# A change to a kernel

A Trainium2 kernel in raw Bass. Each change is traced through the code before it is run; then its result is given, and at the end why.

## The inputs

From the reference program:

~~~python
kernel_name = 'mk_macaron_d1_jaxref_r4_d4a4eb'
~~~

The reference program's inputs, by name, type and shape:

~~~text
L0_attn_x: float32 [2, 2048, 256]
L0_attn_norm_w: float32 [256]
L0_attn_W_in: float32 [1024, 256]
L0_attn_conv_w: float32 [512, 1, 4]
L0_attn_conv_b: float32 [512]
L0_attn_W_dt: float32 [512, 512]
L0_attn_b_dt: float32 [512]
L0_attn_W_B: float32 [16, 512]
L0_attn_W_C: float32 [16, 512]
L0_attn_A_log: float32 [512, 16]
L0_attn_D_param: float32 [512]
L0_attn_W_out: float32 [256, 512]
L0_attn_residual_scale: float32 []
L0_ffn_w1: float32 [1024, 256]
L0_ffn_b1: float32 [1024]
L0_ffn_w2: float32 [256, 1024]
L0_ffn_b2: float32 [256]
~~~

## The kernel

This version passes the check below. Parts that the changes do not touch are left out, as marked.

~~~python
import math
from collections import namedtuple
from contextlib import ExitStack
import concourse.bass as bass
from concourse import mybir
F32 = mybir.dt.float32
F32R = mybir.dt.float32r
ALU = mybir.AluOpType
ACT = mybir.ActivationFunctionType
AX = mybir.AxisListType
P = 128
B, L, D = 2, 2048, 256
E = 512
N = 16
H = 1024
TAPS = 4
KD, KE, KH = D // P, E // P, H // P
TT = 256
TILES = L // TT
G = B * TT // P
COLS = B * TT
S = 10
W = S + 1
ROWS = KE * B * N
# ... lines 25 to 38 left out
Pre = namedtuple("Pre", """sync gpsimd tensor scalar vector dt_u store_last stored order turn_of
    ring_done ring_read sg_out xc_out r_out u_out dt_out bc_out u_ready r_ready x1_ready t2_done t3_done conv_steps xc_ready
    zT_ready yT_ready dt_place""")
def pre_stage(nc, dram, w, areas, banks, sem):
    own, first, second, spare = areas
    RING, GF, XT = 4, 4, 3
    LAST = TILES - 1
# ... lines 46 to 56 left out
    yT = first.put("yT", [P, KD, COLS])
    x1 = first.put("x1", [P, G, D])
    r = spare.put("r", [P, G, D])
    zn = spare.put("zn", [P, G, D])
    xbuf = second.put("xbuf", [P, KE, B, TAPS - 1 + TT])
    cv = second.put("cv", [P, KE, COLS])
    win = second.put("win", [P, KD, 2 * E])
    zT = second.put("zT", [P, KD, COLS])
    wdt = second.put("wdt", [P, KE, E])
    sg = second.put("sg", [P, KE, COLS])
    xc = second.put("xc", [P, 2, KE, COLS])
    v = second.put("v", [P, KE, COLS])
    dt_place = second.offset
    dt = second.put("dt", [P, KE, COLS])
    u = second.put("u", [P, KE, COLS])
    bcs = second.put("bcs", [P, P])
    wbc = own.put("wbc", [P, KE, 2 * N])
    convw = own.put("convw", [P, KE, TAPS])
    convb = own.put("convb", [P, KE])
    bdt = own.put("bdt", [P, KE])
    normw = own.put("normw", [P, KD])
    dtbias = own.put("dtbias", [P, 1])
    warm = own.put("warm", [P, 1])
    vz, rz, s1, s2 = (own.put(f"ln2_{n}", [P, G]) for n in ("vz", "rz", "s1", "s2"))
    ln1 = Rows(own, sem, "ln1")
    ln2 = Rows(own, sem, "ln2")
    raw1 = sg[:].rearrange("p a c -> p (a c)").rearrange("p (k h) -> p k h", k=KD)
    raw2 = xc[:, 0].rearrange("p a (c d) -> p (a c) d", d=D)
    w1n = u[:].rearrange("p a (c d) -> p (a c) d", d=D)
    w2n = dt[:].rearrange("p a c -> p (a c)").rearrange("p (k h) -> p k h", k=KD)
    pad = cv
    raw1_in, raw2_in, w1n_in, w2n_in, b_in, p_in, padded = (
        sem(n) for n in ("raw1_in", "raw2_in", "w1n_in", "w2n_in", "b_in", "p_in", "padded"))
    filled, consts, set_up, pad_zero, halo_done = (
        sem(n) for n in ("filled", "consts", "set_up", "pad_zero", "halo_done"))
    signs, sums, means, warmed = (sem(n) for n in ("signs", "sums", "means", "warmed"))
    xn_ready, t1_done, hi_ready, lo_ready = (sem(n) for n in ("xn_ready", "t1_done", "hi_ready", "lo_ready"))
    ring_done, ring_read = sem("ring_done"), sem("ring_read")
    split_hi, split_lo = sem("split_hi"), sem("split_lo")
    dn_done, yT_ready, t2_done, x1_ready = (sem(n) for n in ("dn_done", "yT_ready", "t2_done", "x1_ready"))
    ln2_steps, rz_ready, r_ready, zn_ready = (sem(n) for n in ("ln2_steps", "rz_ready", "r_ready", "zn_ready"))
    vz_ready = sem("vz_ready")
    t3_done, zT_ready, conv_steps, xc_ready = (sem(n) for n in ("t3_done", "zT_ready", "conv_steps", "xc_ready"))
    th_ready, dt_ready, u_ready = sem("th_ready"), sem("dt_ready"), sem("u_ready")
    r_out, sg_out, bc_out, dt_out, u_out = (sem(n) for n in ("r_out", "sg_out", "bc_out", "dt_out", "u_out"))
    x_in = [sem(f"x_in{q}") for q in range(XT)]
    xc_out = [sem(f"xc_out{q}") for q in range(2)]
    order = [("up", i, m) for i in range(2) for m in range(KH)]
    for i in range(TILES):
        if i >= 1:
            order.append(("bc", i - 1, 0))
        order += [("x", i, m) for m in range(KE)]
        if i >= 1:
            order.append(("bt", i - 1, 0))
        if 1 <= i < LAST:
            order += [("up", i + 1, m) for m in range(KH)]
        order += [("gate", i, m) for m in range(KE)]
        order += [("dt", i, m) for m in range(KE)]
    order += [("bc", TILES - 1, 0), ("bt", TILES - 1, 0)]
    use = {what: n for n, what in enumerate(order)}
    CONV = KE * TAPS
    def steps(i):
        return bass.ds(i * TT, TT)
# ... lines 120 to 125 stand in the diff
        sp.wait_ge(u_ready, i + 1)
        store(sp, "u", u[:], u_out, i)
    def store_last(sp, k):
        name, tile, ready, done = ("dt", dt, dt_ready, dt_out) if k < KE else ("u", u, u_ready, u_out)
        c = k % KE
        sp.wait_ge(ready, LAST + 1)
        sp.dma_start(dram[name][:, c * B:(c + 1) * B, steps(LAST)],
# ... lines 133 to 143 stand in the diff
        dve.tensor_tensor(u[:], dt[:], xc[:, i % 2], ALU.mult).then_inc(u_ready, 1)
    def sync(sp, scan, post):
        def load_x(i, *batches):
            if i >= XT:
                sp.wait_ge(x1_ready, i - XT + 1)
            for b in batches:
                sp.dma_start(xt[i % XT][:, 2 * b:2 * b + 2, :],
                             dram["x"][b, steps(i), :].rearrange("(h p) d -> p h d", p=P)
                             ).then_inc(x_in[i % XT], 16)
        def store_r(i):
            sp.wait_ge(r_ready, G * (i + 1))
            for b in range(B):
                sp.dma_start(dram["r"][b, steps(i), :].rearrange("(h p) d -> p h d", p=P),
                             r[:, 2 * b:2 * b + 2, :]).then_inc(r_out, 16)
        def store_bc(i):
            sp.wait_ge(ring_read, use["bc", i, 0] + 1)
            for q in range(G):
                t = i * TT + q % 2 * P
                sp.dma_start(dram["bc"][:, q // 2, t:t + P], bcs[q * 2 * N:(q + 1) * 2 * N, :]).then_inc(bc_out, 16)
        load_x(0, 0)
        sp.dma_start(raw1[:, 0], dram["w1T"][0:P]).then_inc(raw1_in, 16)
        sp.dma_start(w1n[:, 0:4], dram["w1"][0:H // 2].rearrange("(m p) k -> p m k", p=P)).then_inc(w1n_in, 16)
        load_x(1, 0, 1)
        sp.dma_start(w.b1[:], dram["b1"]).then_inc(b_in, 16)
        sp.dma_start(raw2, dram["w2T"].rearrange("(k p) d -> p k d", p=P)).then_inc(raw2_in, 16)
        sp.dma_start(w.b2[:], dram["b2"]).then_inc(b_in, 16)
        sp.dma_start(w2n, dram["w2"].rearrange("(k p) h -> p k h", p=P)).then_inc(w2n_in, 16)
        for dst, src in ((win[:], dram["winT"].rearrange("(k p) m -> p k m", p=P)),
                         (convw[:], dram["convw"]), (convb[:], dram["convb"]),
                         (normw[:], dram["normw"]), (bdt[:], dram["bdt"]),
                         (wdt[:], dram["wdtT"].rearrange("(k p) m -> p k m", p=P)),
                         (wbc[:], dram["wbcT"].rearrange("(k p) m -> p k m", p=P))):
            sp.dma_start(dst, src).then_inc(p_in, 16)
        load_x(2, 0, 1)
        sp.wait_ge(pad_zero, 1)
        n = LP - L
        zero = pad[:].rearrange("p a c -> p (a c)")[:, 0:KE * B * n].rearrange("p (a c) -> p a c", c=n)
        sp.dma_start(dram["dt"][:, :, L:LP], zero).then_inc(padded, 16)
        sp.dma_start(dram["u"][:, :, L:LP], zero).then_inc(padded, 16)
        sp.dma_start(dram["bc"][:, :, L:LP], zero[0:2 * N, 0:B, :]).then_inc(padded, 16)
        for b in range(B):
            sp.dma_start(dram["ub"][b, L:L + S].rearrange("t v x -> (t v) x"),
                         pad[0:S * SPLITS].rearrange("p a c -> p (a c)")[:, 0:ROW]).then_inc(padded, 16)
        store_r(0)
        for i in range(TILES):
            if i + XT < TILES:
                load_x(i + XT, 0, 1)
            if i >= 1:
                store_bc(i - 1)
            if i in (6, 7):
                scan.load_piece(sp, i - 5)
                for half in range(2):
                    scan.store_piece(sp, i - 6, half)
            if i >= 2:
# ... lines 198 to 215 stand in the diff
                sp.wait_ge(padded, 80)
                scan.load_first(sp)
        store_bc(LAST)
    def gpsimd(pool, scan):
        pool.memset(w.ident[:], 0.0).then_inc(filled, 1)
        pool.memset(w.mhalf[:], -0.5).then_inc(filled, 1)
        pool.wait_ge(filled, 2)
        pool.affine_select(out=w.ident[:], in_=w.ident[:], compare_op=ALU.not_equal, fill=1.0,
                           base=0, pattern=[[-1, P]], channel_multiplier=1).then_inc(consts, 1)
        def rstd1(i):
            pool.wait_ge(ln1.var_ready, i + 1)
            if i >= 1:
                pool.wait_ge(xn_ready, G * i)
            pool.tensor_tensor(ln1.rs[:], ln1.ve[:], w.mhalf[:], ALU.pow).then_inc(ln1.rstd_ready, 1)
        def norm2(i):
            pool.wait_ge(vz_ready, i + 1)
            if i >= 1:
                pool.wait_ge(zn_ready, G * i)
            pool.tensor_tensor(rz[:], vz[:], w.mhalf[:], ALU.pow).then_inc(rz_ready, 1)
            if i >= 1:
                pool.wait_ge(ln2_steps, 2 * i)
            pool.tensor_tensor(ln2.rs[:], ln2.ve[:], w.mhalf[:], ALU.pow).then_inc(ln2.rstd_ready, 1)
            pool.wait_ge(ln2.rstd_ready, i + 1)
            if i >= 1:
                pool.wait_ge(r_out, 32 * i)
                pool.wait_ge(r_ready, G * i)
            pool.tensor_scalar(s1[:], ln2.rs[:], 1.0, None, ALU.add).then_inc(ln2_steps, 1)
            pool.tensor_tensor(s2[:], ln2.mv[:, :, 0], ln2.rs[:], ALU.mult).then_inc(ln2_steps, 1)
            pool.wait_ge(ln2_steps, 2 * i + 2)
            for k in range(G):
                pool.tensor_scalar(r[:, k, :], x1[:, k, :], s1[:, k:k + 1], s2[:, k:k + 1],
                                   ALU.mult, ALU.subtract).then_inc(r_ready, 1)
        rstd1(0)
        rstd1(1)
        norm2(0)
        for i in range(TILES):
            if i + 2 < TILES:
                rstd1(i + 2)
            if i >= 1:
                scan.spread_b(pool, i - 1, 0, 2)
            if i + 1 < TILES:
                norm2(i + 1)
            if i >= 1:
                scan.spread_b(pool, i - 1, 2, G)
    def tensor(pe, scan):
        def fill(what):
            n = use[what]
            if n >= RING:
                pe.wait_ge(ring_read, n - RING + 1)
            return psR[:, n % RING, :]
        def turn_xn(i):
            pe.wait_ge(xn_ready, G * (i + 1))
            for k in range(KD):
                for q in range(G):
                    mm = pe.transpose(psT[:, k, q * P:(q + 1) * P], xn[:, q, k * P:(k + 1) * P], w.ident[:])
                mm.then_inc(t1_done, 1)
        def up(i):
            pe.wait_ge(hi_ready, KD * (i + 1))
            pe.wait_ge(lo_ready, KD * (i + 1))
            for m in range(KH):
                out = fill(("up", i, m))
                for k in range(KD):
                    for half in range(2):
# ... lines 279 to 316 left out
        def project_dt(i, m0, m1):
            for m in range(m0, m1):
                out = fill(("dt", i, m))
                for k in range(KE):
                    mm = pe.matmul(out, wdt[:, k, m * P:(m + 1) * P], xc[:, i % 2, k, :],
                                   start=(k == 0), stop=(k == KE - 1))
                mm.then_inc(ring_done, 1)
        def project_last():
            for x in range(2):
                pe.wait_ge(xc_ready, 2 * LAST + x + 1)
                for m in range(KE):
                    out = fill(("dt", LAST, m)) if x == 0 else psR[:, use["dt", LAST, m] % RING, :]
                    for k in (2 * x, 2 * x + 1):
                        mm = pe.matmul(out, wdt[:, k, m * P:(m + 1) * P], xc[:, LAST % 2, k, :],
# ... lines 331 to 333 left out
        def project_bc(i):
            out = fill(("bc", i, 0))
            for k in range(KE):
                for q in range(G):
                    mm = pe.matmul(out[q * 2 * N:(q + 1) * 2 * N, 0:P], wbc[:, k, :],
                                   xc[:, i % 2, k, q * P:(q + 1) * P], start=(k == 0), stop=(k == KE - 1),
                                   tile_position=(0, q * 2 * N))
# ... lines 341 to 355 left out
        for i in range(TILES):
# ... lines 357 to 370 left out
            if i < LAST:
                pe.wait_ge(xc_ready, 2 * (i + 1))
# ... lines 373 to 381 left out
    def scalar(act, scan, post):
# ... lines 383 to 414 left out
        def silu_xc(i, *halves):
            for c in halves:
                act.wait_ge(conv_steps, CONV * i + (c + 1) * KE * TAPS // 2)
                if i >= 2 and c == 0:
                    act.wait_ge(xc_out[i % 2], 16 * (i // 2))
                    act.wait_ge(u_ready, i - 1)
                act.activation(xc[:, i % 2, 2 * c:2 * c + 2, :], cv[:, 2 * c:2 * c + 2, :],
                               ACT.Silu).then_inc(xc_ready, 1)
        def silu_gate(i):
            if i >= 1:
                act.wait_ge(sg_out, 16 * i)
            for m in range(KE):
                src = held(("gate", i, m))
                act.activation(sg[:, m, :], src, ACT.Silu).then_inc(ring_read, 1)
# ... lines 429 to 434 left out
        def tanh_v(i):
            act.wait_ge(ring_read, use["dt", i, KE - 1] + 1)
            act.activation(v[:], v[:], ACT.Tanh, scale=SHARP / (DT_HALF + 1e-8),
                           bias=dtbias[:]).then_inc(th_ready, 1)
# ... lines 439 to 446 left out
        def copy_bt(i):
            src = held(("bt", i, 0))
            if i == LAST:
                act.wait_ge(ring_read, use["bt", i, 0])
            scan.copy_bt(act, i, src[:, 0:P].rearrange("p (q n) -> p q n", n=2 * N)[:, :, 0:N], ring_read)
        act.dma_start(xt[0][:, 2:4, :], dram["x"][1, steps(0), :].rearrange("(h p) d -> p h d", p=P)
                      ).then_inc(x_in[0], 16)
        act.dma_start(raw1[:, 1], dram["w1T"][P:2 * P]).then_inc(raw1_in, 16)
        act.dma_start(w1n[:, 4:8], dram["w1"][H // 2:H].rearrange("(m p) k -> p m k", p=P)).then_inc(w1n_in, 16)
        act.wait_ge(raw1_in, 32)
        act.activation(w.s1[:], raw1, ACT.Sign).then_inc(signs, 1)
        act.wait_ge(set_up, 1)
        act.activation(warm[:], dtbias[:], ACT.Gelu).then_inc(warmed, 1)
        high_x(0)
        act.wait_ge(b_in, 32)
        act.wait_ge(means, 1)
        gelus(0, 0, 4)
        act.wait_ge(raw2_in, 16)
        act.activation(w.s2[:], raw2, ACT.Sign).then_inc(signs, 1)
        gelus(0, 4, KH)
        high_x(1)
        act.wait_ge(means, 3)
        scale_y(0, 0)
        scale_y(0, 1)
        gelus(1, 0, KH)
        act.wait_ge(p_in, 16 * 7)
        act.wait_ge(set_up, 1)
        for i in range(TILES):
            copy_z(i)
            if i == LAST:
                scan.tanhs(act, 0, 24, 30)
            if i in (6, 7):
                scan.high_piece(act, i - 6, psD[:, 0], 0, E)
            if i >= 1:
                copy_bc(i - 1)
            if i < LAST:
                copy_x(i, 0, KE)
                if i >= 1:
                    copy_bt(i - 1)
            else:
                for m in range(KE):
                    copy_x(i, m, m + 1)
                    if m < KE - 1:
                        scan.tanhs(act, 0, 30 + 2 * m, 32 + 2 * m)
                copy_bt(i - 1)
                scan.tanhs(act, 0, 36, 41)
            if 1 <= i < LAST:
                gelus(i + 1, 0, KH)
            if i + 2 < TILES:
                high_x(i + 2)
            if i < LAST:
                silu_xc(i, 0, 1)
                silu_gate(i)
                scale_y(i + 1, 0)
            else:
                silu_xc(i, 0)
                silu_gate(i)
                silu_xc(i, 1)
            if i >= 1:
                tanh_v(i - 1)
            if i < LAST:
                scale_y(i + 1, 1)
            if i == 4:
                scan.decay_rates(act)
                post.residual_scale(act)
            if i == LAST - 1:
# ... lines 513 to 527 stand in the diff
            if i >= 1:
                dve.wait_ge(t1_done, KD * i)
            for k in range(G):
                dve.tensor_scalar(xn[:, k, :], xt[i % XT][:, k, :], ln1.mv[:, k, 0:1], ln1.rs[:, k:k + 1],
                                  ALU.subtract, ALU.mult).then_inc(xn_ready, 1)
        def stats1(i):
            dve.wait_ge(x_in[i % XT], 32 * (i // XT + 1))
            if i >= 1:
                dve.wait_ge(xn_ready, G * i)
            ln1.on_dve(dve, xt[i % XT], i, 1e-5)
        def low_x(i):
            for k in range(KD):
                dve.wait_ge(hi_ready, KD * i + k + 1)
                dve.tensor_tensor(xT[:, 1, k, :], psT[:, k, :], xT[:, 0, k, :].bitcast(F32),
                                  ALU.subtract).then_inc(lo_ready, 1)
        def split_g(i, m0, m1):
            if i >= 1 and m0 == 0:
                dve.wait_ge(dn_done, KD * i)
            for m in range(m0, m1):
                dve.wait_ge(ring_read, use["up", i, m] + 1)
                dve.tensor_copy(g[:, 0, m, :], gf[:, m % GF, :]).then_inc(split_hi, 1)
                dve.wait_ge(split_hi, KH * i + m + 1)
                dve.tensor_tensor(g[:, 1, m, :], gf[:, m % GF, :], g[:, 0, m, :].bitcast(F32),
                                  ALU.subtract).then_inc(split_lo, 1)
        def residual(i):
            dve.wait_ge(t2_done, i + 1)
            if i >= 1:
                dve.wait_ge(r_ready, G * i)
                dve.wait_ge(zn_ready, G * i)
            dve.tensor_tensor(x1[:], psN[:], xt[i % XT][:], ALU.add).then_inc(x1_ready, 1)
            dve.wait_ge(x1_ready, i + 1)
            if i >= 1:
                dve.wait_ge(ln2_steps, 2 * i)
                dve.wait_ge(rz_ready, i)
            ln2.on_dve(dve, x1, i, 1e-5)
            dve.tensor_scalar(vz[:], ln2.mv[:, :, 1], 1.0 + 1e-6, 1e-6 * 1e-5, ALU.mult, ALU.add).then_inc(vz_ready, 1)
        def apply2(i):
            dve.wait_ge(rz_ready, i + 1)
            if i >= 1:
                dve.wait_ge(t3_done, KD * i)
            for k in range(G):
                dve.tensor_scalar(zn[:, k, :], x1[:, k, :], ln2.mv[:, k, 0:1], rz[:, k:k + 1],
                                  ALU.subtract, ALU.mult).then_inc(zn_ready, 1)
        def convolve(i, part):
            if i >= 1 and part == 0:
                dve.wait_ge(xc_ready, 2 * i)
            n = CONV * i + part * CONV // 2
            for c0 in (2 * part,):
                for tap in range(TAPS):
                    for c in (c0, c0 + 1):
                        if tap == 0:
                            dve.wait_ge(ring_read, use["x", i, c] + 1)
                        else:
                            dve.wait_ge(conv_steps, n - 1)
                        out = cv[:, c, :].rearrange("p (b t) -> p b t", b=B)
                        src = xbuf[:, c, :, tap:tap + TT]
                        if tap == 0:
                            dve.tensor_scalar(out, src, convw[:, c, 0:1], convb[:, c:c + 1],
                                              ALU.mult, ALU.add).then_inc(conv_steps, 1)
                        else:
                            dve.scalar_tensor_tensor(out=out, in0=src, scalar=convw[:, c, tap:tap + 1],
                                                     in1=out, op0=ALU.mult, op1=ALU.add
                                                     ).then_inc(conv_steps, 1)
# ... lines 591 to 602 left out
        dve.memset(dtbias[:], -DT_MID * SHARP / (DT_HALF + 1e-8)).then_inc(set_up, 1)
# ... lines 604 to 622 left out
        for i in range(TILES):
# ... lines 624 to 640 left out
            if i >= 1:
                dt_u(dve, i - 1)
# ... lines 643 to 649 left out
    return Pre(sync, gpsimd, tensor, scalar, vector, dt_u, store_last, stored, order, use,
               ring_done, ring_read, sg_out, xc_out, r_out, u_out, dt_out, bc_out, u_ready, r_ready, x1_ready, t2_done,
               t3_done, conv_steps, xc_ready, zT_ready, yT_ready, dt_place)
# ... lines 653 to 657 left out
NCH = KE * N
# ... lines 659 to 668 left out
ROW = E + N * W
LAST_EVEN = (UNITS - 6 - B) // (QB * B) - 2
assert LAST_EVEN % 2 == 0 and (NB - 1) % QB == 0
Scan = namedtuple("Scan", """sync gpsimd tensor scalar vector load_first load_units tanhs decay_rates decay_scale masks
    decay_ready y_out y_copied squares load_piece turn_piece high_piece low_piece store_piece ut_lo
# ... lines 674 to 696 left out
def scan_stage(nc, dram, w, areas, banks, sem, pre):
    own, first, second, spare = areas
    dtc = own.put("dtc", [P, 2, KE * B, DB * S])
    bc = [own.put(f"bc{q}", [P, B, N, S]) for q in range(RING)]
# ... lines 701 to 704 left out
    bt = own.put("bt", [P, G, N])
    bts = own.put("bts", [P, 2, G, N], F32R)
    spread = own.put("spread", [P, 2, 2, N, W], F32R)
# ... lines 708 to 716 left out
    b0 = own.put("b0", [P, B, N, 2])
# ... lines 718 to 726 left out
    EDGE = COLS - 2 * N * W
# ... lines 728 to 743 left out
    norm_ready, hc_ready, y_summed, y_copied = (sem(n) for n in ("norm_ready", "hc_ready", "y_summed", "y_copied"))
# ... lines 745 to 759 left out
    def relayout(sp, c):
        sp.wait_ge(pre.bc_out, 16 * G * (tile_of((c + 1) * CT) + 1))
        for b in range(B):
            sp.dma_start(
                dram["blk"][c * CB:(c + 1) * CB, b, :, :].rearrange("k n t -> n k t"),
                dram["bc"][N:2 * N, b, c * CT:(c + 1) * CT].rearrange("n (k t) -> n k t", t=S)
# ... lines 766 to 772 left out
    def load_bc(sp, j):
        sp.dma_start(bc[j % RING][:], dram["blk"][j:j + 1].rearrange("o b n t -> o (b n t)")
                     .broadcast_to([P, B * N * S])).then_inc(bc_in[j % RING], 16)
# ... lines 776 to 786 left out
    def load_first(sp):
# ... lines 788 to 792 left out
        for b in range(B):
            sp.dma_start(b0[:, b], dram["bc"][0:N, b:b + 1, 0:2].rearrange("n b t -> b n t")
                         .broadcast_to([P, N, 2])).then_inc(s_in, 16)
# ... lines 796 to 799 left out
    def load_units(sp):
        sp.wait_ge(ub_zero, URING)
        for m in range(URING):
            load_unit(sp, m)
# ... lines 804 to 859 left out
    def spread_b(pool, i, q0, q1):
# ... lines 861 to 870 left out
        for q in range(q0, q1):
            if G * i + q >= 2:
                pool.wait_ge(b_out[q % 2], 2 * 16 * ((G * i + q) // 2))
            pool.tensor_tensor(
                spread[:, q % 2], bts[:, :, q].bitcast(F32).unsqueeze(3).broadcast_to([P, 2, N, W]),
                mask[:, (i * TT // P + q % 2) % (S // 2)].unsqueeze(1).unsqueeze(1).broadcast_to([P, 2, N, W]),
# ... lines 877 to 904 left out
    def sync(sp, pre, post):
# ... lines 906 to 913 left out
        after = {piece_unit(k) // B: k for k in range(B, PIECES)}
# ... lines 915 to 922 left out
                y_at[x0 + QP if x0 in dt_at else x0] = c
        for j in range(NB):
            c, k = j // CB, j % CB
            dc, dk = chunk_of(j)
            if j in dt_at:
                sp.wait_ge(tanh_done, (dt_at[j][0] - 1) * NCH)
                load_dt(sp, dt_at[j][0], dt_at[j][1:])
            if 1 <= j <= 2 * KE:
                pre.store_last(sp, j - 1)
            if j in (6, 8, 10, 12):
                store_b(sp, TILES - 1, j // 2 - 3, j // 2 - 2)
            if k == 1 and c + 2 < CHUNKS:
                relayout(sp, c + 2)
            if j - QP in after and after[j - QP] < 2 * B:
                store_piece(sp, after[j - QP], 1)
            for m in ((j + 1) * B + URING - B, (j + 1) * B + URING - B + 1):
                if m < UNITS:
                    load_unit(sp, m)
            if j - QP in after and after[j - QP] >= 2 * B:
                store_piece(sp, after[j - QP], 1)
            if j - 3 in after:
                store_piece(sp, after[j - 3], 0)
            if j - 4 in after and after[j - 4] + 1 < PIECES:
                load_piece(sp, after[j - 4] + 1)
            if j + RING - 1 < NB:
                if (j + RING - 1) % CB == 0:
                    sp.wait_ge(blk_out, ((j + RING - 1) // CB + 1) * 32)
                if j > 0:
                    sp.wait_ge(hc_ready, j * B)
                load_bc(sp, j + RING - 1)
            if j in y_at:
                store_y(y_at[j], CQ)
            if dc == DCHUNKS - 1 and dk in (3, 5, 6, 8, 10, 11, 13, 14):
                sp.wait_ge(decay_ready, (j - 1) * B)
                post.fetch(sp, dk // 10, {3: "y", 5: "xc", 6: "sg", 8: "r", 10: "y", 11: "xc", 13: "sg", 14: "r"}[dk])
        last = (QUADS - 1) // CQ
        for c in range(len(y_at), last):
            store_y(c, CQ)
        store_y(last, QUADS - last * CQ)
    def gpsimd(pool):
        pool.memset(ones[:], 1.0 / CLAMP ** 2).then_inc(consts, 1)
        def norm(m):
            b = m % B
            if m >= B:
                pool.wait_ge(carry_ready, m - B + 1)
            pool.wait_ge(q_held, m + 1)
            pool.tensor_tensor(rc[:, b:b + 1], qs[:, b:b + 1], w.mhalf[:, 0:1], ALU.pow).then_inc(norm_ready, 1)
        def weigh(m):
            j, b = m // B, m % B
            pl, at = quad_of(j)
            if b == 0:
                pool.wait_ge(bc_in[j % RING], 16 * (j // RING + 1))
            for x in range(2):
                pool.wait_ge(h_ready[x], m + B + 1)
            if b == 0 and at == 0 and pl >= 2:
                pool.wait_ge(y_summed, pl - 1)
            pool.tensor_tensor(
                hc[:, pl % 2, :, at * S:(at + 1) * S]
                .rearrange("p (c b n) e -> p c b n e", c=KE, b=B)[:, :, b],
                state(m)[:, :, 0:S].rearrange("p (c n) e -> p c n e", c=KE),
                bc[j % RING][:, b].unsqueeze(1).broadcast_to([P, KE, N, S]),
                ALU.mult).then_inc(hc_ready, 1)
        norm(0)
        norm(1)
        pool.wait_ge(pre.ring_read, len(pre.order))
        pool.wait_ge(pre.sg_out, 16 * TILES)
        pool.wait_ge(pre.xc_out[0], 16 * TILES // 2)
        pool.wait_ge(pre.u_ready, TILES - 1)
        for m in range(UNITS):
            if B <= m + 1 < UNITS:
                norm(m + 1)
            if m >= 1:
                weigh(m - 1)
            if m in (8, 12, 16, 20):
                spread_b(pool, TILES - 1, m // 4 - 2, m // 4 - 1)
        weigh(UNITS - 1)
    def tensor(pe, post):
        def total(m):
            b = m % B
            pe.wait_ge(sq_ready, m + 1)
            if m >= 1:
                pe.wait_ge(q_held, m)
            pe.matmul(psQ[:, b:b + 1], ones[:], ss[:, b:b + 1], start=True, stop=True).then_inc(sum_ready, 1)
        def inputs(m):
            pe.wait_ge(ub_in[m % URING], 16 * (m // URING + 1))
            for c in range(KE):
                if m >= B and c % (KE // 2) == 0:
                    pe.wait_ge(h_ready[c // (KE // 2)], m + 1)
                mm = pe.matmul(psI[m % B][:, c * N * W:(c + 1) * N * W], ub[m % URING][:, c * P:(c + 1) * P],
                               ub[m % URING][:, E:], start=True, stop=True)
            mm.then_inc(inp_ready, 1)
        def readout(p, n0, n1):
            if n0 == 0:
                pe.wait_ge(hc_ready, (quad_start(p) + quad_blocks(p)) * B)
                if p == QUADS - 1:
                    pe.wait_ge(q_held, UNITS)
                elif y_before(p) >= 0:
                    pe.wait_ge(y_copied, y_before(p) + 1)
            wide = quad_blocks(p) * S
            for n in range(n0, n1):
                rhs = hc[:, p % 2].rearrange("p (c n) t -> p c n t", n=N)[:, :, n, 0:wide]
                mm = pe.matmul(banks[:, y_bank(p), 0:KE * B * wide], w.ident[:], rhs,
                               start=(n == 0), stop=(n == N - 1))
            if n1 == N:
                mm.then_inc(y_summed, 1)
        def keep_busy(times):
            for _ in range(times):
                pe.matmul(banks[:, 5, 0:KE * B * QB * S], w.ident[:], w.s1[:, 0, 0:KE * B * QB * S].bitcast(F32),
                          start=True, stop=True)
        pieces = {piece_unit(k): k for k in range(B, PIECES)}
        each = N // (QB * B)
        pe.wait_ge(consts, 1)
# ... lines 1035 to 1045 stand in the diff
                total(m + B)
                inputs(m + B)
            if m >= UNITS - 6:
                q, k = (m - UNITS + 6) // 2, (m - UNITS + 6) % 2 * (KE // 2)
                pe.wait_ge(ut_lo, halves(PIECES))
                pe.wait_ge(y_copied, LAST_EVEN + 1)
                post.project(pe, 0, q, k, k + KE // 2)
            if m == UNITS - 1:
                post.project(pe, 0, G - 1, 0, KE)
            p, part = (m - B) // (QB * B), (m - B) % (QB * B)
            if p >= 0:
                readout(p, part * each, (part + 1) * each)
            if m < QB * B + B:
                keep_busy(2 if m < B else 1)
            for x in range(2):
                if m - x in pieces:
                    turn_piece(pe, pieces[m - x], psT, x * KE // 2, (x + 1) * KE // 2)
            for c in range(KE):
                if m - 4 - c in pieces:
                    subtract_high(pe, pieces[m - 4 - c], psT, c)
        readout(QUADS - 1, 0, N)
    def decay_rates(act):
        act.wait_ge(a_in, 16)
        act.activation(a16[:], a16[:], ACT.Tanh, scale=SHARP / (A_HALF + 1e-8)).then_inc(a_steps, 1)
        act.wait_ge(a_steps, 1)
        act.activation(a16[:], a16[:], ACT.Exp, scale=A_HALF / SHARP).then_inc(a_steps, 1)
    def decay_scale(dve):
        dve.wait_ge(a_steps, 2)
        dve.tensor_scalar(a16[:], a16[:], -SHARP / (DTA_HALF + 1e-8), None, ALU.mult).then_inc(a_steps, 1)
    def tanhs(act, c, lo, hi):
        if lo == 0:
            act.wait_ge(dt_in[c % 2], 32 * (c // 2 + 1))
            if c == 0:
                act.wait_ge(a_steps, 3)
        for r in range(lo, hi):
            if c >= 1 and r // GR < blocks_of(c - 1):
                act.wait_ge(decay_ready, (first_of(c - 1) + r // GR + 1) * B)
            k = r // N
            act.activation(
                tanh_rows(c, r),
                dtc[:, c % 2, k * B:(k + 1) * B, 0:blocks_of(c) * S].rearrange("p b (k e) -> p k b e", e=S),
                ACT.Tanh, scale=a16[:, r:r + 1]).then_inc(tanh_done, 1)
    def squares(act, m):
        b = m % B
        for x in range(2):
            act.wait_ge(h_ready[x], m + 1)
        if m >= B:
            act.wait_ge(sum_ready, m - B + 1)
        act.activation(sq[:, b, :], state(m - B)[:, :, S], ACT.Square,
                       accum_out=ss[:, b:b + 1]).then_inc(sq_ready, 1)
    def scalar(act, pre, post):
        def decays(m):
            j, b = m // B, m % B
            c, k = chunk_of(j)
            if k == 0 and b == 0:
                act.wait_ge(tanh_done, (c + 1) * NCH)
            if m >= DRING:
                act.wait_ge(h_ready[1], m - DRING + B + 1)
            act.activation(
                decay[:, m % DRING].rearrange("p (g i e) -> p g i e", g=DB, e=W)[:, :, :, 1:],
                tanh_block(j, b), ACT.Exp, scale=DTA_HALF / SHARP).then_inc(decay_ready, 1)
        def copy_y(p):
            wide = quad_blocks(p) * S
# ... lines 1109 to 1129 left out
            spare = FB * GR + m - 1
            if c == 0 and FB * GR <= spare < NCH:
                half.append(spare)
            return c + 1, half, due
        pieces = {piece_unit(k): k for k in range(B, PIECES)}
        for m in range(AHEAD):
            decays(m)
        for m in range(UNITS):
            c, rows, due = rows_at(m)
            if m == 1:
                act.wait_ge(pre.r_out, 32 * TILES)
            if m + B < UNITS:
                squares(act, m + B)
            for r in rows:
                tanhs(act, c, r, r + 1)
            for n in due:
                if n < UNITS:
                    decays(n)
            p, late = divmod(m - QB * B - B, QB * B)
            if p >= 0 and late == (1 if p <= LAST_EVEN else 0):
                copy_y(p)
            if m - UNITS + 16 in (0, 3, 6, 9):
                post.scale_xc(act, (m - UNITS + 16) // 3)
            for x in range(2):
                if m - 2 - x in pieces:
                    high_piece(act, pieces[m - 2 - x], psT, x * E // 2, (x + 1) * E // 2)
                if m - 8 - x in pieces:
                    copy_low(act, pieces[m - 8 - x], psT, x * E // 2, (x + 1) * E // 2)
        for p in range(QUADS - 2, QUADS):
            copy_y(p)
    def vector(dve, pre, post):
        def clamp(m):
            b = m % B
            dve.wait_ge(sum_ready, m + 1)
            dve.tensor_scalar(qs[:, b:b + 1], psQ[:, b:b + 1], 3.0e38, 1.0, ALU.min, ALU.max).then_inc(q_held, 1)
        def carry(m):
            b = m % B
            dve.wait_ge(norm_ready, m + 1)
            dve.wait_ge(inp_ready, m + 1)
            dve.tensor_scalar(inp(m)[:, :, 0], state(m - B)[:, :, S], rc[:, b:b + 1], None, ALU.mult
                              ).then_inc(carry_ready, 1)
        def scan(m, x):
            if x == 0:
                dve.wait_ge(decay_ready, m + 1)
                if m >= 2 * B:
                    dve.wait_ge(hc_ready, m - 2 * B + 1)
                dve.wait_ge(carry_ready, m + 1)
            half = slice(x * HR * W, (x + 1) * HR * W)
            dve.tensor_tensor_scan(state(m).rearrange("p r e -> p (r e)")[:, half], decay[:, m % DRING, half],
                                   psI[m % B][:, half], 0.0, ALU.mult, ALU.add).then_inc(h_ready[x], 1)
        dve.wait_ge(pre.xc_ready, 2 * TILES)
        dve.wait_ge(pre.zT_ready, KD * TILES)
        dve.wait_ge(pre.yT_ready, KD * TILES)
        dve.wait_ge(pre.ring_done, pre.turn_of["gate", TILES - 1, KE - 1] + 1)
        dve.memset(decay[:].rearrange("p q (r e) -> p (q r) e", e=W)[:, :, 0], 0.0).then_inc(zeroed, 1)
        dve.wait_ge(s_in, 48)
        for b in range(B):
            for x in range(2):
                kh = slice(x * KE // 2, (x + 1) * KE // 2)
                dve.tensor_tensor(
                    state(b - B)[:, x * HR:(x + 1) * HR, S].rearrange("p (c n) -> p c n", n=N),
                    u0[:, :, 0].rearrange("p (c b) -> p b c", b=B)[:, b, kh].unsqueeze(2)
                    .broadcast_to([P, KE // 2, N]),
# ... lines 1193 to 1201 stand in the diff
            if B <= m + 1 < UNITS:
                clamp(m + 1)
            scan(m, 1)
            k = m - UNITS + 15
            if k in (0, 3, 6, 9):
                post.skip_first(dve, k // 3)
            if k in (1, 4, 7, 10):
                post.gate_first(dve, k // 3)
    return Scan(sync, gpsimd, tensor, scalar, vector, load_first, load_units, tanhs, decay_rates, decay_scale, masks,
                decay_ready, y_out, y_copied, squares, load_piece, turn_piece, high_piece, low_piece,
                store_piece, ut_lo, spread_b, store_b, copy_bt, b_split, clear_units)
Post = namedtuple("Post", """sync gpsimd tensor scalar vector load_params fetch project residual_scale residual_steps
    scale_xc skip_first gate_first""")
def post_stage(nc, dram, out, w, areas, banks, sem, pre, scan):
    own, first, second, spare = areas
    GF, MID, LAST = 4, 6, TILES - 1
    psT, psX, psM, psD = banks[:, 0:2], banks[:, 2:4].rearrange("p k (h d) -> p (k h) d", d=D), banks[:, 4:6], banks[:, 6:8]
    dpar = own.put("dpar", [P, KE])
    rscale = own.put("rscale", [P, 1])
    ln = Rows(own, sem, "q_ln")
    ys, xc, sg, r = [], [], [], []
    for q in range(2):
        ys.append(first.put(f"q_ys{q}", [P, KE, COLS]))
        xc.append(first.put(f"q_xc{q}", [P, KE, COLS]))
        sg.append(first.put(f"q_sg{q}", [P, KE, COLS]))
        r.append(first.put(f"q_r{q}", [P, G, D]))
        if q == 0:
            wout = first.put("wout", [P, KE, D])
    x2 = first.put("q_x2", [P, 2, G, D])
    xn = first.put("q_xn", [P, G, D])
    xT = first.put("q_xT", [P, 2, KD, COLS], F32R)
    g = second.put("q_g", [P, 2, KH, COLS], F32R)
    gf = second.put("q_gf", [P, GF, COLS])
    yT = second.put("q_yT", [P, KD, COLS])
    res = second.put("q_res", [P, 2, G, D])
    par_in, w_in, scale_steps, scaled = sem("par_in"), sem("w_in"), sem("scale_steps"), sem("scaled")
    y_in, xc_in, sg_in, r_in = ([sem(f"{n}{q}") for q in range(2)] for n in ("y_in", "xc_in", "sg_in", "r_in"))
    skipped, gated, proj_done, x2_ready = (sem(n) for n in ("skipped", "gated", "proj_done", "x2_ready"))
    xn_ready, t1_done, hi_ready, lo_ready = (sem(f"q_{n}") for n in ("xn_ready", "t1_done", "hi_ready", "lo_ready"))
    up_done, gelu_done, split_hi, split_lo = (sem(f"q_{n}") for n in ("up_done", "gelu_done", "split_hi", "split_lo"))
    dn_done, yT_ready, t2_done, res_ready = (sem(f"q_{n}") for n in ("dn_done", "yT_ready", "t2_done", "res_ready"))
    stored = [sem(f"stored{q}") for q in range(2)]
    def steps(i):
        return bass.ds(i * TT, TT)
    def load_params(sp):
        sp.dma_start(dpar[:], dram["dpar"]).then_inc(par_in, 16)
        sp.dma_start(rscale[:], dram["rscale"].broadcast_to([P, 1])).then_inc(par_in, 16)
    def fetch(sp, i, what):
        def load(name, tile, done):
            sp.dma_start(tile[i % 2][:].rearrange("p a (b t) -> p (a b) t", b=B),
                         dram[name][:, :, steps(i)]).then_inc(done[i % 2], 16)
        if what == "y":
            if i >= 2:
                sp.wait_ge(proj_done, i - 1)
            chunk = quad_of(((i + 1) * TT - 1) // S)[0] // CQ
            for q in range(2):
                sp.wait_ge(scan.y_out[q], 16 * (chunk // 2 + (q <= chunk % 2)))
            load("y", ys, y_in)
        if what == "xc":
            sp.wait_ge(pre.xc_out[i % 2], 16 * (i // 2 + 1))
            load("xc", xc, xc_in)
        if what == "sg":
            sp.wait_ge(pre.sg_out, 16 * (i + 1))
# ... lines 1265 to 1275 left out
    def sync(sp):
        def store(i):
            for b in range(B):
                sp.wait_ge(res_ready, i + 1 + (b if i == LAST else 0))
                sp.dma_start(out[b, steps(i), :].rearrange("(h p) d -> p h d", p=P),
                             res[:, i % 2, 2 * b:2 * b + 2, :]).then_inc(stored[i % 2], 16)
        for i in range(TILES):
            if i + 2 < TILES:
                for what in ("y", "xc", "sg", "r"):
                    fetch(sp, i + 2, what)
            if i >= 1:
                store(i - 1)
        store(TILES - 1)
# ... lines 1289 to 1407 left out
    def skip(dve, i, k):
# ... lines 1409 to 1411 left out
        dve.scalar_tensor_tensor(out=ys[i % 2][:, k, :], in0=xc[i % 2][:, k, :],
# ... lines 1413 to 1419 left out
    def scale_xc(act, k):
# ... lines 1421 to 1426 left out
        act.activation(banks[:, 3], xc[0][:, k, :], ACT.Copy, scale=dpar[:, k:k + 1]).then_inc(scaled, 1)
# ... lines 1428 to 1544 left out
def build(nc, dram, out):
# ... lines 1546 to 1550 left out
    dram["xc"] = scratch("xc", (P, KE * B, L))
    dram["sg"] = scratch("sg", (P, KE * B, L))
    dram["y"] = scratch("y", (P, KE * B, LP))
    dram["bc"] = scratch("bc", (2 * N, B, LP))
    dram["blk"] = scratch("blk", (CHUNKS * CB, B, N, S))
# ... lines 1556 to 1567 left out
        pre = pre_stage(nc, dram, w, areas(), banks, sem)
        scan = scan_stage(nc, dram, w, areas(), banks, sem, pre)
# ... lines 1570 to 1628 left out
~~~

## The check

Each version is built for the chip and then run in the instruction-level simulator with its race detector on. The run must end, and the outputs must be finite and agree with the reference within bounds. A version can fail by a data race, a semaphore race, a deadlock, NaN or inf, wrong values, a read of memory that it has not written, or a refusal by the build. The simulator fills memory that was never written with NaN and refuses most reads of bytes that still belong to an earlier tile. The race detector takes semaphore waits and drains, with what follows from them, as order. Queue order serves between TensorE's matmuls and transposes, except in the row-tile case below; on another engine it does not order a compute instruction's write after an earlier compute instruction's read, whatever the distance. It also counts as data races, when nothing orders them, two engines on one PSUM bank and 32-partition quadrant, reads included; two matmuls from different row tiles of one tiling mode into one bank and quadrant; and two Pool instructions in which different Q7 cores both read or both write the same 16 partitions, the cores being counted from each operand's start partition. A wait on an engine's compute instruction covers its earlier compute instructions. Most reads of SBUF or PSUM bytes last written under another tensor's name are refused, padding included.

## Change 1, to the kernel above

~~~diff
--- before.py
+++ after.py
@@ -120,6 +120,9 @@
     def store(sp, name, tile, done, i):
         sp.dma_start(dram[name][:, :, steps(i)],
                      tile.rearrange("p a (b t) -> p (a b) t", b=B)).then_inc(done, 16)
+    def store_xc(sp, i):
+        sp.wait_ge(xc_ready, 2 * (i + 1))
+        store(sp, "xc", xc[:, i % 2], xc_out[i % 2], i)
     def store_dt_u(sp, i):
         sp.wait_ge(dt_ready, i + 1)
         store(sp, "dt", dt[:], dt_out, i)
@@ -133,11 +136,12 @@
                      tile[:, c, :].rearrange("p (b t) -> p b t", b=B)).then_inc(done, 16)
     def stored(i):
         return 16 * (i + 1) if i < LAST else 16 * (LAST + KE)
-    def dt_u(dve, i):
+    def dt_u(dve, i, between=lambda: None):
         dve.wait_ge(th_ready, i + 1)
         if i >= 1:
             dve.wait_ge(dt_out, 16 * i)
         dve.tensor_scalar(dt[:], v[:], DT_HALF / SHARP, DT_MID, ALU.mult, ALU.add).then_inc(dt_ready, 1)
+        between()
         dve.wait_ge(dt_ready, i + 1)
         if i >= 1:
             dve.wait_ge(u_out, 16 * i)
@@ -198,18 +202,21 @@
                 scan.store_b(sp, i - 2, 2, G)
             if i >= 1:
                 scan.store_b(sp, i - 1, 0, 2)
-            sp.wait_ge(xc_ready, 2 * (i + 1))
-            store(sp, "xc", xc[:, i % 2], xc_out[i % 2], i)
+            if i == LAST:
+                scan.load_units(sp)
+            else:
+                store_xc(sp, i)
             sp.wait_ge(ring_read, use["gate", i, KE - 1] + 1)
             store(sp, "sg", sg[:], sg_out, i)
             if i >= 1:
                 store_dt_u(sp, i - 1)
+            if i == LAST:
+                store_xc(sp, i)
             if i == 4:
                 scan.load_piece(sp, 0)
             if i < LAST:
                 store_r(i + 1)
             else:
-                scan.load_units(sp)
                 scan.store_b(sp, LAST - 1, 2, G)
             if i == 3:
                 post.load_params(sp)
@@ -513,15 +520,18 @@
                 scan.tanhs(act, 0, 0, 24)
             if i < LAST:
                 softplus(i, 0, KE)
-        scan.tanhs(act, 0, 41, 52)
-        scan.squares(act, 0)
-        scan.squares(act, 1)
+            if i == LAST - 1:
+                act.wait_ge(warmed, 1)
+                act.activation(warm[:], dtbias[:], ACT.Silu).then_inc(warmed, 1)
+        scan.tanhs(act, 0, 41, 55)
         softplus(LAST, 0, KE)
         tanh_v(LAST)
         copy_bc(LAST)
-        scan.tanhs(act, 0, 52, 54)
+        scan.squares(act, 0)
+        scan.squares(act, 1)
+        scan.tanhs(act, 0, 55, 57)
         copy_bt(LAST)
-        scan.tanhs(act, 0, 54, KE * N)
+        scan.tanhs(act, 0, 57, KE * N)
     def vector(dve, scan, post):
         def apply1(i):
             dve.wait_ge(ln1.rstd_ready, i + 1)
@@ -1035,11 +1045,11 @@
         pe.wait_ge(pre.zT_ready, KD * TILES)
         pe.wait_ge(pre.yT_ready, KD * TILES)
         pe.wait_ge(ut_lo, B)
-        inputs(0)
-        inputs(1)
         pe.wait_ge(pre.ring_read, len(pre.order))
         for m in range(B):
             total(m)
+        inputs(0)
+        inputs(1)
         keep_busy(5)
         for m in range(UNITS):
             if m + B < UNITS:
@@ -1193,9 +1203,10 @@
                     b0[:, b, :, 0].unsqueeze(1).broadcast_to([P, KE // 2, N]),
                     ALU.mult).then_inc(h_ready[x], 1)
         dve.wait_ge(zeroed, 1)
-        pre.dt_u(dve, TILES - 1)
-        clamp(0)
-        clamp(1)
+        def clamps():
+            clamp(0)
+            clamp(1)
+        pre.dt_u(dve, TILES - 1, clamps)
         for m in range(UNITS):
             carry(m)
             scan(m, 0)
~~~

### Trace

1. The diff, hunk by hunk.
 - `store_xc` is factored out: wait on `xc_ready`, then the `xc[:, i % 2]` store, counted by `xc_out[i % 2]`.
 - `dt_u` gains `between`, called after the `dt` write and before the `u` write.
 - `sync`, i = LAST = 7: `load_units` moves ahead of the `sg` store; the `xc` store moves behind `store_dt_u(6)`.
 - `scalar`: a Silu into `warm` at i = 6, incrementing `warmed`. The tail becomes rows 41-54, softplus, `tanh_v`, `copy_bc`, squares 0 and 1, rows 55-56, `copy_bt`, rows 57-63.
 - `tensor` of the scan: `inputs(0)` and `inputs(1)` move behind the `ring_read` wait and both `total`s.
 - `vector` of the scan: both clamps run inside `dt_u(LAST)`, between `dt` and `u`.

2. `store_xc` for i < 7 issues the same wait and DMA in the same position. At i = 7 it waits `xc_ready >= 16`, stores slot 1, and takes `xc_out[1]` from 48 to 64. The earlier increments reached 48 before `silu_xc(7)` wrote the slot (`act.wait_ge(xc_out[i % 2], 16 * (i // 2))` = 48). No two stores therefore share that semaphore in flight. The printed later waits are Post's `fetch`, which asks 16 * (i // 2 + 1), at most 64 for i = 7. Every increment still arrives.

3. The SP queue at i = 7: could `load_units` hang ahead of the stores it now precedes? It begins with `sp.wait_ge(ub_zero, URING)`. The clearing routine and the body of `load_unit` are left out. `clear_units` appears in no printed body of Pool or the printed ACT loop, so its caller is also left out. The printed work of tile 7 on DVE can be tested. `dt_u(6)` needs `dt_out >= 96` and `u_out >= 96`, which are the stores of tiles 0 to 5, issued by i = 6. `convolve(7)` needs `xc_ready >= 14` and ring reads. `silu_gate(7)` needs `sg_out >= 112`, issued at i = 6. `silu_xc(7)` needs `xc_out[1] >= 48` and `u_ready >= 6`. None needs a store that now lies behind `load_units`, so no cycle shows.

4. Does moving `load_units` lose an order on the bytes of `ub`? Waits formerly ahead of it: `xc_ready >= 16`, the gate's `ring_read`, and `dt_ready` and `u_ready >= 7`. The wait kept is `ub_zero`, whose clears themselves write `ub` and must already be ordered behind the former tenants of the bytes they touch. How much of `ub` they cover, and where `ub` lies, is left out. The DRAM side is visible in part: the stores of pieces 0 and 1 at i = 6 and 7, and `store_b(6, 0, 2)`, are still issued before it. `store_b(6, 2, G)` was already after it. The remaining doubt is about unprinted placement only.

5. The `sg` store at i = 7 no longer follows the SP wait on `xc_ready >= 16`. Does it need it? It reads `sg`, and `use["gate", 7, 3] + 1` on `ring_read` is incremented by the ACT instructions that write `sg`. That wait covers the data.

6. `warm`: the new activation has `act.wait_ge(warmed, 1)` after the Gelu that wrote `warm`, which closes the write after write. It reads `dtbias`, a whole [P, 1] tile set by memset and covered by `act.wait_ge(set_up, 1)`. No printed wait on `warmed` asks for another value. Silu and a [P, 1] bias-free operand are legal on ACT.

7. `dt_u(LAST, clamps)`, a cycle test. DVE writes the initial states (`h_ready`), waits `zeroed`, waits `th_ready >= 8` and `dt_out >= 112`, writes `dt`, then `clamp(0)` waits `sum_ready >= 1`.
 - `sum_ready` comes from `total(0)`, behind `ring_read >= len(order)` and `sq_ready >= 1`.
 - The last `ring_read` comes from `copy_bt(7)`, behind squares 0 and 1 on ACT.
 - The squares wait `h_ready` 1 and 2 on both halves, incremented before `dt_u`.
 - `th_ready` 8 comes from `tanh_v(7)`, ahead of the squares; it needs only the `dt` ring reads of softplus.
 - `total(1)` waits `q_held >= 1`, which `clamp(0)` gives; `clamp(1)` then waits `sum_ready >= 2`.
 - `dt_out >= 112` needs `store_dt_u(6)`, behind the gate reads of tile 7, which ACT performs in its loop.
 The chain ends; there is no cycle. PE needs no `u` of tile 7 here.

8. `q_held` used to come after `u`; now it precedes it. Who leaned on that? `norm` writes `rc` from `qs`, and the first `weigh` waits `h_ready[x] >= 3`, a scan that stands after `u` on DVE. `total(1)` and later totals write `psQ` only. `u` itself still waits `dt_ready >= 8` and `u_out >= 112`. `store_last` waits `dt_ready` or `u_ready >= 8`. Nothing printed loses its order.

9. `psQ` bank: `clamp(0)` reads while PE could write? `total(1)` waits `q_held >= 1`; the loop's `total(2)` waits `q_held >= 2`. `inputs(0)` and `inputs(1)` between them write `psI`, whose 704 fp32 columns per unit span more than a bank. Whether they share `psQ`'s bank cannot be read from the left-out lines, but before the change `inputs(2)` already ran near clamps in the loop, behind `h_ready`. Moving the first inputs later puts them behind all ring reads, a stronger order. `carry(0)` still waits `inp_ready >= 1`, and DVE reaches it after `u`.

10. Does `inputs` after `total` hang on `ub_in`? Those DMAs are issued by `load_units`, now earlier. `total` needs no `ub`. `keep_busy` follows as before.

11. ACT tail. Rows 41-54, 55-56 and 57-63 still cover 41 to 63 once each; each increments `tanh_done`, total 64. With c = 0 there is no `decay_ready` wait. Rows 52-54 now run before softplus and before the squares' `h_ready` wait. Could their destination still hold a live tile? `tanh_rows` is left out; rows 41-51 already ran at that place and rows 0-23 ran in tile 6, so the printed lines give no sign of a special boundary at 52.

12. The squares are later: `decays` writes `decay` and still follows them on ACT, so the `h_ready` wait that carries DVE's waits on the pre stage still stands ahead. `softplus(7)` moved ahead of the squares has no printed need of them, and `sq` and `ss` are read only behind `sq_ready`.

13. Weighing: the riskiest new access is the earlier DMA into `ub`, closed on the printed lines by `sp.wait_ge(ub_zero, URING)`. The next is the clamp wait inside `dt_u`, closed because the squares need only `h_ready` 1 and 2, incremented before `dt_u`, and `tanh_v(LAST)` and `copy_bt(LAST)` need no clamp. A race through unprinted placement of `ub` or rows 52-54 is possible but unsupported. The forecast is a pass.

Verdict before the run: it passes the check (chance of passing: 71 in 100).

### Result

The version failed with a data race.

~~~text
RaceCondition: Single-core race (core 0)
WRITE(hc_126) without proper synchronization with prior op READ(xc_74) that updates xc_out1 to 64, but this WRITE only waited on xc_out1 >= 48. The prior op is SDMA packets on HWDGE queue of SP (qSPDynamicHW) engines 0,1,2,3,4,5,6,7,8,9,10,11,12,13,14,15 (#186 on engine 0).
Prior Instruction I-457 :  SP DMACopy wait:S[xc_ready]>=16 out=[dt.float32@scratch_xc_set+1792:[[2048, 1024], [1, 1], [1, 256]]] in=[dt.float32@xc_74_set+2048:[[4096, 128], [256, 8], [1, 256]]] queue=qSPDynamicHW mode=Copy oob_is_err=True cce_op=AluOpType.bypass single_packet=False ant_dge_precooked=False  update:S[xc_out1]+=16
Current Instruction I-3711 :  PL TensorTensor wait:S[h_ready1]>=5 out=[dt.float32@hc_126_set+5120:[[10240, 128], [1280, 4], [40, 16], [1, 10]]] in=[dt.float32@h_125_set+1408:[[2816, 128], [11, 64], [1, 10]], dt.float32@bc1_100_set:[[320, 128], [0, 4], [1, 160]]] op=AluOpType.mult  update:S[hc_ready]++1
Prior Instruction Traceback:
  File 
~~~

## Trying a fix

The message, cut at its traceback, sets I-457, the SP store of `xc` slot 1 for tile 7 (`xc_ready` >= 16, `xc_out1` to 64), against I-3711, the Pool `weigh(2)` (`h_ready1` >= 5) writing the second half of `hc`. Its 48 is what reached Pool through `silu_xc(7)`. Pool itself waits only `pre.xc_out[0]`, `pre.sg_out >= 128`, `ring_read` and `u_ready`. Formerly the tile 7 `xc` store preceded the `sg` store on the same rings, so the `sg` writes that `sg_out` counts followed the `xc` reads. The diff's `if i == LAST: store_xc(sp, i)` puts that store behind `sg` and `store_dt_u(6)`, and the cover is gone. Pool must wait for `xc_out[1]` at 64. A wait beside that for slot 0 precedes every `weigh` and leaves the new store order intact.

~~~diff
--- before.py
+++ after.py
@@ -998,4 +998,5 @@
         pool.wait_ge(pre.sg_out, 16 * TILES)
         pool.wait_ge(pre.xc_out[0], 16 * TILES // 2)
+        pool.wait_ge(pre.xc_out[1], 16 * TILES // 2)
         pool.wait_ge(pre.u_ready, TILES - 1)
         for m in range(UNITS):
~~~

Slot 1 is stored for tiles 1, 3, 5 and 7, so 64 is its final count and every read of it precedes each `hc` write. DVE scans inherit the order through `hc_ready`. The last store needs `xc_ready` 16 and the SP work of tile 7, none of which printed lines place behind this Pool wait, so no deadlock is expected. A second race may be hidden: an early ACT or DVE write over the same bytes, or placement of `ub`. A pass is likely. Chance of passing: 84 in 100.

The patched version passed the check.

The pass confirms that Pool's missing wait on slot 1 was the fault that the check met, and no second race showed. The patched version was not run on a chip. The patch cures it: 64 is the store's own completion. The wait also holds `weigh(0)` and `weigh(1)`, whose half of `hc` the message does not name, so some overlap there may be given up. The change's store order stays whole. One sentence of the try is too wide: `scan` waits `hc_ready` only for m >= 2 * B, so the DVE scans of units 0 to 3 do not inherit the order through it; the race that the message names is on the write of `hc`, not on theirs.

## Why change 1 failed

The deciding rule is the one the Trainium skill's DMA page gives: on one engine and queue, a completed later descriptor means that an earlier one has finished reading. It says nothing about a descriptor queued behind the completed one. Before the change `sg_out` at its full count protected the bytes under `hc`, though no wait of Pool named slot 1; both stores have the same shape and so spread alike over the engines.

On a chip, a late store could read bytes that `weigh` has overwritten and send wrong `xc` to DRAM. The hazard is real; how often it would strike is not run, and the long chain before `weigh(2)` may usually hide it.

The trace in hindsight. Step 2 stopped short. That the printed later waits are Post's `fetch` holds for `xc_out[1]`, the semaphore that it counts, but the step did not ask what held back the next writer of slot 1's bytes. Pool's scan body prints `pool.wait_ge(pre.xc_out[0], 16 * TILES // 2)`, a wait on slot 0 alone, beside `pool.wait_ge(pre.sg_out, 16 * TILES)`. Asking who guarded slot 1 would have led to the old issue order.

Step 5 examined the moved pair only for the data that the `sg` store reads, not for what a wait on `sg_out` had implied about the store ahead of it. Step 8 cleared the first `weigh` through `h_ready[x] >= 3`, which orders it after scans, not after the `xc` store of tile 7. Step 13 ranked `ub` as the riskiest access and forecast a pass; the reordered store was the risk. The patched version keeps the early `load_units` and passes. The recounted numbers of steps 3, 7 and 11 hold.

To carry over. When a DMA store moves behind another on its queue, find every wait on the other store's semaphore and check whether it also covered the moved store's reads before its source bytes are reused. A wait list naming one slot's semaphore of two is a place to look.
